# A change to a kernel

A Trainium2 kernel in raw Bass. Each change is traced through the code before it is run; then its result is given, and at the end why.

## The inputs

From the reference program:

~~~python
kernel_name = 'mk_metaformer_d4_conv_nhwc256_r4_afb31f'
~~~

The reference program's inputs, by name, type and shape:

~~~text
x: float32 [16, 16, 16, 64]
L0_conv_w1: float32 [64]
L0_conv_b1: float32 [1]
L0_conv_w2: float32 [64]
L0_conv_b2: float32 [1]
L0_conv_w3: float32 [64]
L0_conv_b3: float32 [1]
L0_ffn_attention_mask: float32 [8, 1, 1, 1024]
L0_ffn_wr: float32 [64, 1]
L0_ffn_br: float32 [1]
L0_ffn_w1: float32 [64, 256]
L0_ffn_b1: float32 [256]
L0_ffn_w2: float32 [256, 64]
L0_ffn_b2: float32 [64]
L1_conv_om_kernel: float32 [3, 3, 64, 27]
L1_conv_om_bias: float32 [27]
L1_conv_kernel: float32 [576, 64]
L1_conv_bias: float32 [64]
L1_ffn_gate_w: float32 [64, 8]
L1_ffn_gate_b: float32 [8]
L1_ffn_W1: float32 [8, 64, 128]
L1_ffn_b1: float32 [8, 128]
L1_ffn_W2: float32 [8, 128, 64]
L1_ffn_b2: float32 [8, 64]
L2_conv_W: float32 [64, 64]
L2_ffn_router_w: float32 [8, 64]
L2_ffn_w1: float32 [8, 64, 64]
L2_ffn_b1: float32 [8, 64]
L2_ffn_w2: float32 [8, 64, 64]
L2_ffn_b2: float32 [8, 64]
L3_conv_w: float32 [64, 64, 3, 3]
L3_conv_b: float32 [64]
L3_conv_u1: complex64 [64, 1, 1, 1]
L3_conv_u2: complex64 [1, 64, 1, 1]
L3_conv_u3: complex64 [1, 1, 3, 1]
L3_ffn_Wr: float32 [64, 8]
L3_ffn_br: float32 [8]
L3_ffn_ln_g: float32 [8, 64]
L3_ffn_ln_b: float32 [8, 64]
L3_ffn_W1: float32 [8, 64, 256]
L3_ffn_b1: float32 [8, 256]
L3_ffn_W2: float32 [8, 256, 64]
L3_ffn_b2: float32 [8, 64]
~~~

## The kernel

This version passes the check below. Parts that the changes do not touch are left out, as marked.

~~~python
from contextlib import ExitStack
import concourse.bass as bass
from concourse import mybir
F32 = mybir.dt.float32
F32R = mybir.dt.float32r
BF16 = mybir.dt.bfloat16
I32 = mybir.dt.int32
ALU = mybir.AluOpType
ACT = mybir.ActivationFunctionType
AX = mybir.AxisListType
P = 128
C = 64
IMG = 16
NT = 4
BLK = NT * P
PIX = IMG * IMG
E = 8
NB = 8
# ... lines 19 to 29 left out
MOE0 = {3: 0, 5: 8, 7: 16}
PAIRS = E // 2
PAIR0 = {3: 0, 5: 32, 7: 64}
STEP0 = {0: 0, 1: 4, 2: 8, 5: 16}
# ... lines 34 to 49 left out
def metaformer(nc, a, out):
    ctx = ExitStack()
    with ctx:
        def sb(name, shape, dt=F32):
            return ctx.enter_context(nc.sbuf_tensor(name, shape, dt))
        def sem(name):
            return ctx.enter_context(nc.semaphore(name))
        banks = ctx.enter_context(nc.psum_tensor("banks", [P, 8, 512], F32))
        bank = [banks[:, i, :] for i in range(8)]
        X = sb("X", [P, NB * NT, C])
# ... lines 60 to 84 left out
        euler = sb("euler", [P, NT * E])
        prio = sb("prio", [P, NT, E])
        before = sb("before", [P, 2, PIX])
# ... lines 88 to 148 left out
        Wg = {3: sb("Wg3", [P, E]), 5: sb("Wg5", [P, E]), 7: sb("Wg7", [C, E])}
        bg = {3: sb("bg3", [P, E]), 7: sb("bg7", [P, E])}
        W1_hi = {s: sb(f"W1_hi{s}", [P, n, P], F32R) for s, n in W1_SLICES.items()}
        W1_lo = {s: sb(f"W1_lo{s}", [P, n, P], F32R) for s, n in W1_SLICES.items()}
        W1 = {1: view(region, 0, (2, P)), 3: view(cwide_rows, 0, (E, P)), 5: view(cwide_rows, 1024, (E // 2, P)),
              7: sb("W1_7", [P, 2 * E, P])[:]}
        W2 = {3: sb("W2_3", [P, E, C]), 5: sb("W2_5", [P, E // 2, 2 * C]), 7: sb("W2_7", [P, 2 * E, C])}
        b1 = {3: sb("b1_3", [P, E]), 5: sb("b1_5", [P, E // 2]), 7: sb("b1_7", [P, 2 * E])}
        b2 = {3: sb("b2_3", [P, PAIRS]), 5: sb("b2_5", [P, PAIRS]), 7: sb("b2_7", [P, PAIRS])}
        wgrow = sb("wgrow", [E, C])
        lng = sb("lng", [E, 2, C])
        lngT = sb("lngT", [P, 2, E])
        hid = view(scratch, 0, (4, BLK))
        lg = sb("lg", [P, NT, E])
        ex = sb("ex", [P, NT, E])
        mx = sb("mx", [P, NT])
        sc = sb("sc", [P, NT, E])
        oh1 = sb("oh1", [P, NT, E])
        oh2 = sb("oh2", [P, NT, E])
        l2 = sb("l2", [P, NT, E])
        zz = sb("zz", [P, NT])
        m2 = sb("m2", [P, NT])
        ex2 = sb("ex2", [P, NT])
        cwf = sb("cwf", [P, NT, E])
        cw = [sb(f"cw{u}", [P, NT, 2 * E], F32R) for u in range(2)]
        cwT = sb("cwT", [2 * E, BLK], F32R)
        select = sb("select", [2 * E, PAIRS, P], F32R)
# ... lines 176 to 208 left out
        bsq = sb("bsq", [C, 2])
        asq = sb("asq", [C, 2])
        au = sb("au", [C, 2])
# ... lines 212 to 218 stand in the diff
        x0_loaded = sem("x0_loaded")
        x1_loaded = sem("x1_loaded")
        ko_loaded = sem("ko_loaded")
# ... lines 222 to 260 left out
        l2_done = sem("l2_done")
        y_ready = sem("y_ready")
        pair_copied = sem("pair_copied")
# ... lines 264 to 270 stand in the diff
        wide_psum = sem("wide_psum")
        wide_copied = sem("wide_copied")
        pair_used = sem("pair_used")
# ... lines 274 to 301 left out
        ch_act = sem("ch_act")
# ... lines 303 to 310 left out
        def bcast(ap, n):
            return row(ap).to_broadcast([n, ap.shape[0]])
# ... lines 313 to 371 left out
        def _(sp):
            sp.dma_start(X[:, 0:NT, :], x_v[:, 0:NT, :]).then_inc(x0_loaded, 16)
# ... lines 374 to 376 left out
            sp.dma_start(X[:, NT:2 * NT, :], x_v[:, NT:2 * NT, :]).then_inc(x1_loaded, 16)
            for dst, src in gate_bias_loads:
                sp.dma_start(dst, src).then_inc(bias_loaded, 16)
            for b in range(2, NB):
                sp.dma_start(X[:, NT * b:NT * b + NT, :], x_v[:, NT * b:NT * b + NT, :]).then_inc(x_loaded, 16)
# ... lines 382 to 384 left out
            with sp.Fori(0, NB) as b:
                sp.wait_ge(block_done, b + (7 * NB + 1 + CREDIT))
                sp.dma_start(out_v[:, bass.ds(b * NT, NT), :], X[:, bass.ds(b * NT, NT), :]).then_inc(stored, 16)
            sp.wait_ge(stored, 16 * NB)
        @block.gpsimd
        def _(pool):
            steps = [0]
            def link(ins):
                steps[0] += 1
                ins.then_inc(pool_step, 1)
                pool.wait_ge(pool_step, steps[0])
# ... lines 396 to 399 left out
            link(pool.memset(minus1[:], -1.0))
            link(pool.affine_select(out=ident[:], in_=ident[:], compare_op=ALU.not_equal, fill=1.0, base=0,
                                    pattern=[[-1, P]], channel_multiplier=1))
            pool.nop().then_inc(consts_ready, 1)
# ... lines 404 to 407 left out
            pool.memset(euler[:], 2.718281828459045)
# ... lines 409 to 411 left out
            def later_constants():
# ... lines 413 to 416 left out
                link(pool.iota(prio[:], [[0, NT], [-1, E]], base=E, channel_multiplier=0,
# ... lines 418 to 431 left out
                pool.nop().then_inc(consts_ready, 1)
            def add(out, x, y):
                link(pool.tensor_tensor(out, x, y, ALU.add))
            def sub(out, x, y):
                link(pool.tensor_tensor(out, x, y, ALU.subtract))
            def mul(out, x, y):
                link(pool.tensor_tensor(out, x, y, ALU.mult))
# ... lines 439 to 442 left out
            def over(v, n, axis):
                w = v.rearrange("p (o h w) -> p o h w", o=1, h=1) if axis == 0 else v.rearrange("p (o h w) -> p o h w", o=1, w=1)
                return w.to_broadcast([P, n, 3, 3])
# ... lines 446 to 456 left out
            def front():
# ... lines 458 to 462 left out
                for r2 in range(2):
                    d2 = dc[:, 0].rearrange("p r (h w) -> p r h w", h=1).to_broadcast([P, 2, 3, 3])
# ... lines 465 to 468 left out
            def seg1(n):
                pool.wait_ge(ch_act, n * 3 + 3)
# ... lines 471 to 474 left out
                mul(bsq[:], vb[:], vb[:])
                pool.nop().then_inc(ch_req, 1)
            def times_q(t):
                for r2 in range(2):
                    ins = pool.tensor_tensor(cp[0:C, r2], t[:, r2:r2 + 1, 0:TAPS].to_broadcast([C, 2, TAPS]), qv[0:C], ALU.mult)
# ... lines 480 to 486 left out
            def squares(count):
                mul(sqv[:, 0:count], dc[:, 0:count], dc[:, 0:count])
                add(sq3[:, 0:count], sqv[:, 0:count, 0], sqv[:, 0:count, 1])
                sum3(nsq[:, 0:count], sq3[:, 0:count])
            def seg2(n):
                pool.wait_ge(ch_act, n * 3 + 4)
# ... lines 493 to 496 left out
                mul(asq[:], au[:], au[:])
                pool.nop().then_inc(ch_req, 1)
                squares(2)
            def seg3(n):
                pool.wait_ge(ch_act, n * 3 + 5)
                sums = msum[:, 2 * TAPS:].rearrange("p (v r) -> p v r", r=2)
                add(nsq[:, 2:4], sums[:, :, 0], sums[:, :, 1])
                link(pool.tensor_tensor(nrm[:], nsq[:], half[:], ALU.pow))
                link(pool.tensor_scalar(scl[:, 3:4], nrm[:, 0:1], 1e-12, None, ALU.add))
                link(pool.tensor_scalar(scl[:, 0:1], scl[:, 3:4], 1e-12, nrm[:, 1:2], ALU.mult, ALU.add))
                mul(scl[:, 4:5], scl[:, 3:4], scl[:, 0:1])
                link(pool.tensor_scalar(scl[:, 5:6], scl[:, 4:5], 1e-12, nrm[:, 2:3], ALU.mult, ALU.add))
# ... lines 509 to 515 stand in the diff
                link(pool.tensor_scalar(va[:], au[:], scl[0:C, 8:9], None, ALU.mult))
                pool.nop().then_inc(ch_req, 1)
            def rewind():
                pool.sem_clear(pool_step)
                steps[0] = 0
            def sigma_start():
# ... lines 522 to 524 left out
                pool.nop().then_inc(ch_req, 1)
            def sigma_matrix():
                pool.wait_ge(ch_act, 2)
                link(pool.tensor_copy(Mm[:].rearrange("p r k -> p (r k)"), msum[:, 0:2 * TAPS]))
                rewind()
            def sigma():
                d_step()
                squares(1)
                link(pool.tensor_tensor(nrm[:, 0:1], nsq[:, 0:1], half[:, 0:1], ALU.pow))
                link(pool.tensor_scalar(scl[:, 0:1], nrm[:, 0:1], 1e-12, None, ALU.add))
                link(pool.tensor_tensor(scl[:, 1:2], nsq[:, 0:1], minus1[:, 0:1], ALU.pow))
                pool.tensor_tensor(invsig[:], scl[:, 0:1], scl[:, 1:2], ALU.mult).then_inc(sig_ready, 1)
            def prep(b, s):
# ... lines 538 to 540 left out
                pool.tensor_tensor(rstd[:], vareps[:], neghalf[:], ALU.pow).then_inc(rstd_ready, 1)
            def prep_token(b, s):
                if s == 7:
                    pool.wait_ge(var2_ready, b + 1)
                    pool.tensor_tensor(rstd[:], vareps[:], neghalf[:], ALU.pow).then_inc(rstd2_ready, 1)
# ... lines 546 to 555 stand in the diff
                    first_half = step is not None and (u == 0 or s == 2)
                    second_half = step is not None and (u == 1 or s == 2)
                    if s == 1 and first_half:
                        seg1(step)
                    if u == 0:
                        prep(i * 2 + 2 - wrap, s_next)
                    elif not wrap:
                        prep(i * 2 + 3, s)
                    elif s_next in EARLY:
# ... lines 565 to 572 stand in the diff
                        prep_token(i * 2 + 3, s)
                    elif s_next in EARLY:
                        prep_token(1, s_next)
                    if s == 2:
                        front()
                    if s != 1 and first_half:
                        seg1(step)
                    if u == 0 and s == 2:
                        rewind()
# ... lines 582 to 589 stand in the diff
                        if s == 0 or s in (1, 5) and not wrap:
                            front()
                        rewind()
                    if s == 3 and wrap and u == 1:
                        front()
                        rewind()
                    if u == 0 and s == 6:
                        split_later(i, s, wrap)
            def split(hi, raw, lo, first=None):
                link(pool.tensor_copy(hi, raw))
                pool.tensor_tensor(lo, raw, (first or hi).bitcast(F32), ALU.subtract).then_inc(split_ready, 1)
            def split_later(i, s, wrap):
# ... lines 602 to 610 left out
                if s == 6:
                    pool.wait_ge(set_vec, 4)
                    w = W1[7][:, bass.ds(i * 4, 4), :].rearrange("p (e j) h -> p e (j h)", j=2)
                    g = lngT[:, 0, bass.ds(i * 2, 2)].rearrange("p (e o) -> p e o", o=1).to_broadcast([P, 2, 2 * P])
# ... lines 615 to 617 left out
                rewind()
# ... lines 619 to 622 left out
            for s in range(8):
                if s not in EARLY:
                    if s in MOE:
                        powers(MOE0[s], s)
                    prep(1, s)
                if s == 0:
                    front()
                    rewind()
                if s == 1:
# ... lines 632 to 634 left out
                    rewind()
                if s == 6:
                    sigma()
                    rewind()
                trips(pool, s, body)
        @block.scalar
        def _(act):
# ... lines 642 to 677 left out
            def slot1(n, at):
                act.wait_ge(ch_pe, n * 3 + 3)
                for v in range(2):
                    ins = act.activation(places(T1[:], v), taps_of(at, v), ACT.Copy)
                ins.then_inc(ch_act, 1)
            def slot2(n, at):
                act.wait_ge(ch_pe, n * 3 + 4)
                for v in range(2):
                    act.activation(places(U[:, 0:1, :], v), taps_of(at, v)[:, 1:2, :], ACT.Copy, scale=-1.0)
                for v in range(2):
                    ins = act.activation(places(U[:, 1:3, :], v), taps_of(at, v), ACT.Copy)
                ins.then_inc(ch_act, 1)
            def slot3(n, at):
                act.wait_ge(ch_pe, n * 3 + 5)
                act.activation(msum[:], at[:, 280:280 + 2 * TAPS + 4], ACT.Copy).then_inc(ch_act, 1)
# ... lines 693 to 699 left out
            def gate_stage(i, s, s_next, wrap):
                for u in range(2):
# ... lines 702 to 708 left out
                    (slot1 if u == 0 else slot3)(i + STEP0[s], bank[7])
                    act.wait_ge(a_feat, b + 1)
                    act.activation(egate[:], feats[:], ACT.Exp, scale=-1.0).then_inc(a_gate, 1)
                    if u == 0:
                        slot2(i + STEP0[s], bank[7])
# ... lines 714 to 721 left out
            def topk_stage(i, s, s_next, wrap):
                for u in range(2):
# ... lines 724 to 731 left out
                    (slot1 if u == 0 else slot3)(i + STEP0[s], bank[7])
# ... lines 733 to 735 left out
                    if u == 0:
                        slot2(i + STEP0[s], bank[7])
# ... lines 738 to 770 left out
            def deform_start(s):
                for u in range(2):
                    gaps = HB[u][:].rearrange("p n (a r) -> p (n a) r", a=4)[:, :, PARTS * HALF:]
                    act.activation(gaps, ones[:, 0:1].rearrange("p (n o) -> p n o", o=1).to_broadcast([P, 4 * NT * TAPS, QUAD - PARTS * HALF]),
# ... lines 775 to 791 left out
            def deform_stage(i, s, s_next, wrap):
                for u in range(2):
                    b = i * 2 + u
                    v = 1 - u
                    more = u == 0 or not wrap
# ... lines 797 to 800 left out
                    if more:
                        hats_start(b + 1)
                    xr_out(n + 2, 2)
                    if more:
# ... lines 805 to 808 left out
                    slot1(b + STEP0[s], bank[6])
                    if more:
# ... lines 811 to 813 left out
                    if more:
# ... lines 815 to 820 left out
                    if more:
# ... lines 822 to 824 left out
                    if more:
# ... lines 826 to 828 left out
                    slot2(b + STEP0[s], bank[6])
# ... lines 830 to 832 left out
                    if more:
                        ht_out(g + 5, (5 * u + 5) % 2, 2)
                        z_out(z + 3, v, 3, v)
                    slot3(b + STEP0[s], bank[6])
                    if more:
# ... lines 838 to 842 left out
                    if not more:
                        act.preload_act_table(ACT.Gelu)
                        gelus(0, 0, s_next, (0,))
                        cw_out(MOE0[s_next], bank[7])
# ... lines 847 to 854 left out
            def cw_out(m, at):
                act.wait_ge(cw_turned, m + 1)
                act.activation(cwT[:], at[0:2 * E, :], ACT.Copy).then_inc(cwt_ready, 1)
# ... lines 858 to 865 left out
            def expert_start(s):
                if s == 3:
                    gelus(0, 0, s, (1,))
                else:
                    cw_out(MOE0[s], bank[4])
                if s == 7:
                    prep(1, s, 1)
            def expert_stage(i, s, s_next, wrap):
                units = units_of(s)
                for u in range(2):
                    m = i * 2 + (MOE0[s] + u)
                    p = i * (2 * PAIRS) + (PAIR0[s] + u * PAIRS)
                    more = u == 0 or not wrap
                    for q, unit in enumerate(units):
                        j = pair_of(s, unit[0])
                        if q == 0 or pair_of(s, units[q - 1][0]) != j:
# ... lines 882 to 893 stand in the diff
                        prep(i * 2 + 2 - wrap, s_next, 0, routed=(s == 7))
                    elif u == 1 and not wrap:
                        prep(i * 2 + 3, s, 1, routed=(s == 7))
# ... lines 897 to 901 left out
                    if more:
# ... lines 903 to 933 left out
            slot2(-1, bank[5])
            act.wait_ge(ch_pe, 2)
            act.activation(msum[:, 0:2 * TAPS], bank[5][:, 280:280 + 2 * TAPS], ACT.Copy).then_inc(ch_act, 1)
# ... lines 937 to 950 left out
        def _(pe):
# ... lines 952 to 960 left out
            def turned_weights():
                pe.transpose(bank[1][0:C, 0:E], wgrow[:], ident[0:E, 0:E])
                for j in range(2):
                    ins = pe.transpose(bank[1][0:C, E * (j + 1):E * (j + 2)], lng[:, j, :], ident[0:E, 0:E])
                ins.then_inc(set_pe, 1)
            def last_bias(half):
                pe.wait_ge(set_vec, 3)
                for c in range(half * E, (half + 1) * E):
# ... lines 969 to 980 left out
            def contract(vec, at):
                m = at[:, 280:280 + 2 * TAPS].rearrange("p (r k) -> p r k", r=2)
                pe.matmul(m, vec[:, 0:1].to_broadcast([C, P]), U[:, 0:2, 0:TAPS], start=True, stop=False)
                pe.matmul(m, vec[:, 1:2].to_broadcast([C, P]), U[:, 1:3, 0:TAPS], start=False, stop=True).then_inc(ch_pe, 1)
            def slot1(n, at, part=None):
                if part != 1:
                    pe.wait_ge(ch_req, n * 3 + 1)
                    pe.matmul(at[:, 276:277], ones[0:C, 0:P], ones[0:C, 0:1], start=True, stop=True)
                times(Ko_taps, va, at, part)
            def slot2(n, at, part=None):
                if part != 1:
                    pe.wait_ge(ch_act, n * 3 + 3)
                    pe.wait_ge(ch_req, n * 3 + 2)
                    pe.matmul(at[:, 298:300], ones[0:C, 0:P], bsq[:], start=True, stop=True)
                times(Ki, vb, at, part)
            def slot3(n, at):
                pe.wait_ge(ch_act, n * 3 + 4)
                pe.wait_ge(ch_req, n * 3 + 3)
                pe.matmul(at[:, 300:302], ones[0:C, 0:P], asq[:], start=True, stop=True)
                contract(au, at)
            def sigma_start():
# ... lines 1002 to 1004 left out
                pe.wait_ge(ch_act, 1)
# ... lines 1006 to 1010 left out
            def turn_v(b, s, u):
                if s or not isinstance(b, int) or b:
                    pe.wait_ge(vt_ready, b + NB * s)
                if s == 7 and (not isinstance(b, int) or b):
# ... lines 1015 to 1050 left out
            def gate_start(s):
# ... lines 1052 to 1057 left out
                pe.wait_ge(ch_act, 2)
# ... lines 1059 to 1070 left out
            def topk_stage(i, s, s_next, wrap):
                for u in range(2):
# ... lines 1073 to 1092 left out
                    if u == 1 and wrap:
                        pe.wait_ge(ch_act, i * 3 + (3 * STEP0[s] + 5))
# ... lines 1095 to 1168 left out
            def deform_stage(i, s, s_next, wrap):
                for u in range(2):
                    b = i * 2 + u
                    v = 1 - u
                    more = u == 0 or not wrap
# ... lines 1174 to 1194 left out
                    if more:
                        pe.wait_ge(omt_ready, b + 2)
                        turn_offsets()
                    else:
                        pe.wait_ge(vt_ready, NB * s_next + 1)
                        logits(MOE0[s_next], s_next, 0)
                    spread_on(2)
                    slot1(step, bank[6], 0)
                    if more:
                        z_next(0, 1)
                    gather(n + 1, 1, u)
                    if more:
                        pe.wait_ge(emask_ready, b + 2)
                    else:
                        pe.wait_ge(lg_ready, MOE0[s_next] + 1)
                    turn_pair(2)
                    spread_on(3)
                    slot1(step, bank[6], 1)
# ... lines 1213 to 1215 left out
                    if more:
                        z_next(1, 3)
                    gather(n + 3, 3, u)
                    pe.wait_ge(ch_act, step * 3 + 3)
# ... lines 1220 to 1228 left out
                    slot2(step, bank[6], 0)
                    if more:
# ... lines 1231 to 1233 left out
                    slot2(step, bank[6], 1)
                    gather(n + 6, 6, u)
                    spread_on(8)
                    if more:
# ... lines 1238 to 1243 left out
                    slot3(step, bank[6])
                    if more:
# ... lines 1246 to 1249 left out
                    if more:
                        spread_on(10)
                    else:
# ... lines 1253 to 1256 left out
                        turn_cw(MOE0[s_next], PAIR0[s_next], 0, bank[7])
# ... lines 1258 to 1263 left out
            def logits(m, s, u):
                for t in range(NT):
                    v = VT[u][:, t * P:(t + 1) * P] if s == 7 else tokens(u, t)
                    ins = pe.matmul(bank[7][:, E * t:E * (t + 1)], v, Wg[s][:], start=True, stop=True)
# ... lines 1268 to 1291 left out
            def turn_cw(m, p, u, at):
                pe.wait_ge(cw_ready, m + 1)
                pe.wait_ge(wide_copied, p + 1)
                for t in range(NT):
                    ins = pe.transpose(at[0:2 * E, t * P:(t + 1) * P], cw[u][:, t, :].bitcast(F32), ident[:])
# ... lines 1297 to 1310 left out
            def expert_early(s):
# ... lines 1312 to 1318 left out
                logits(MOE0[s], s, 0)
            def expert_start(s):
# ... lines 1321 to 1325 left out
                turn_cw(MOE0[s], PAIR0[s], 0, bank[4])
# ... lines 1327 to 1330 left out
            def expert_stage(i, s, s_next, wrap):
                units = units_of(s)
                for u in range(2):
                    b = i * 2 + u
                    m = b + MOE0[s]
                    p = i * (2 * PAIRS) + (PAIR0[s] + u * PAIRS)
                    more = u == 0 or not wrap
                    for q, unit in enumerate(units):
# ... lines 1339 to 1342 left out
                            first(i, u, s, units[q + 1])
                        if q == 0 and more:
                            pe.wait_ge(vt_ready, b + (NB * s + 2))
# ... lines 1346 to 1370 stand in the diff
                    if more:
                        turn_cw(m + 1, p + PAIRS, 1 - u, bank[4])
                        if s == 7:
# ... lines 1374 to 1381 left out
                    if s == 3 and not more:
# ... lines 1383 to 1463 left out
        def _(vec):
            steps = [0]
            def mark(ins):
                steps[0] += 1
                ins.then_inc(vec_step, 1)
            def settle():
                vec.wait_ge(vec_step, steps[0])
            def link(ins):
                mark(ins)
                settle()
            def rewind():
                if steps[0]:
                    settle()
                vec.sem_clear(vec_step)
                steps[0] = 0
# ... lines 1479 to 1483 left out
            def kernel_columns():
                vec.wait_ge(set_pe, 1)
                mark(vec.tensor_copy(Ki[:, 0:8, :].rearrange("i k o -> i (k o)"), bank[0][0:C, :]))
                mark(vec.tensor_copy(Ki[:, 8, :], bank[1][0:C, 0:C]))
                settle()
                vec.nop().then_inc(set_vec, 1)
            def gate_weights():
                vec.wait_ge(gate_loaded, 16 * (len(gate_loads[0]) + len(gate_loads[C])))
                for j, k in enumerate((0, 2, 3)):
                    w = gcol[:, k:k + 1].to_broadcast([P, P])
                    mark(vec.tensor_copy(rep_hi[:, j, :], w))
                settle()
                for j, k in enumerate((0, 2, 3)):
                    w = gcol[:, k:k + 1].to_broadcast([P, P])
                    mark(vec.tensor_tensor(rep_lo[:, j, :], w, rep_hi[:, j, :].bitcast(F32), ALU.subtract))
                settle()
            def constants():
                vec.wait_ge(bias_loaded, 16 * len(gate_bias_loads))
                vec.wait_ge(consts_ready, 2)
                mark(vec.tensor_tensor(fold[:], ident[:, 0:C], ident[:, C:P], ALU.add))
                one_of = [ident[0:2 * E, v * E:(v + 1) * E].rearrange("r (e o) -> r e o", o=1).to_broadcast([2 * E, E, C])
                          for v in range(2)]
                mark(vec.tensor_tensor(select[:].rearrange("r j (v c) -> r (j v) c", v=2), one_of[0], one_of[1], ALU.add))
                mark(vec.tensor_tensor(fold_quads[:], ident[0:2 * QUAD, 0:QUAD], ident[0:2 * QUAD, QUAD:2 * QUAD], ALU.add))
                mark(vec.tensor_scalar(prow_i[:, 0:1], pint[:], 4, None, ALU.logical_shift_right))
                link(vec.tensor_scalar(prow_i[:, 1:2], pint[:], IMG - 1, None, ALU.bitwise_and))
                mark(vec.tensor_scalar(place_i[:, 0:1], pint[:], HALF - 1, None, ALU.bitwise_and))
                link(vec.tensor_scalar(place_i[:, 1:2], pint[:], 2, HALF, ALU.logical_shift_right, ALU.bitwise_and))
                mark(vec.tensor_copy(prow[:], prow_i[:]))
                link(vec.tensor_copy(place[:], place_i[:]))
                link(vec.tensor_tensor(place[:, 1:2], place[:, 1:2], place[:, 0:1], ALU.add))
                for rows, j in ((slice(0, 2 * QUAD), 0), (slice(2 * QUAD, 4 * QUAD), 1)):
                    mark(vec.tensor_scalar(spread[rows, :], ramp[rows, j, :], place[rows, j:j + 1], None, ALU.is_equal))
                for j in range(2):
                    mark(vec.tensor_scalar(grid[:, j], grid[:, j], prow[:, j:j + 1], None, ALU.add))
                settle()
            def later_weights():
                vec.wait_ge(w_loaded, 16 * len(loads))
                link(vec.tensor_copy(W1_hi[1][:], W1[1]))
                vec.tensor_tensor(W1_lo[1][:], W1[1], W1_hi[1][:].bitcast(F32), ALU.subtract).then_inc(set_vec, 1)
                rewind()
            def turned_weights():
                vec.wait_ge(set_pe, 2)
                for rows in (slice(0, C), slice(C, P)):
                    mark(vec.tensor_copy(Wg[5][rows], bank[1][0:C, 0:E]))
                    mark(vec.tensor_copy(lngT[rows], bank[1][0:C, E:3 * E].rearrange("c (j e) -> c j e", j=2)))
                settle()
                vec.nop().then_inc(set_vec, 1)
# ... lines 1532 to 1600 left out
            def xblock(b):
                return X[:, bass.ds(b * NT, NT), :]
            def gate_stage(i, s, s_next, wrap):
                for u in range(2):
# ... lines 1605 to 1607 left out
                    mark(vec.tensor_reduce(rowmax[:], rows, AX.X, ALU.max))
                    mark(vec.tensor_reduce(rowmin[:], rows, AX.X, ALU.min))
                    mark(vec.tensor_scalar(x1[:], bank[4 + u][:, 0:NT], gbias[:, 1:2], None, ALU.add))
                    settle()
                    mark(vec.tensor_scalar(hi1[:], rowmax[:], gbias[:, 0:1], None, ALU.add))
                    mark(vec.tensor_scalar(lo1[:], rowmin[:], gbias[:, 0:1], None, ALU.add))
                    mark(vec.tensor_scalar(xb1[:], x1[:], gbias[:, 0:1], None, ALU.mult))
                    settle()
                    for m in range(2):
                        mark(vec.tensor_scalar(phi[:, 2 * m:2 * m + 2], x1[:, 2 * m:2 * m + 2], hi1[:, m:m + 1], None, ALU.mult))
                        mark(vec.tensor_scalar(plo[:, 2 * m:2 * m + 2], x1[:, 2 * m:2 * m + 2], lo1[:, m:m + 1], None, ALU.mult))
                    settle()
                    link(vec.tensor_tensor(phi[:], phi[:], plo[:], ALU.max))
                    vec.tensor_tensor(ebias[:], xb1[:], phi[:], ALU.subtract).then_inc(a_bias, 1)
# ... lines 1622 to 1624 left out
                    for t in range(NT):
                        m = t // 2
                        mark(vec.scalar_tensor_tensor(junk[:], bank[2 * u + 1][:, m * PIX:(m + 1) * PIX], gbias[:, 2:3],
                                                      Ex[:, t, :], ALU.add, ALU.mult, accum_out=num[:, t:t + 1]))
                        settle()
                    link(vec.reciprocal(den[:], den[:]))
# ... lines 1631 to 1633 left out
                    link(vec.reciprocal(gate[:], egate[:]))
                    for t in range(NT):
                        xt = X[:, bass.ds(b * NT + t, 1), :].rearrange("p o c -> p (o c)")
# ... lines 1637 to 1640 left out
                    rewind()
            def topk_stage(i, s, s_next, wrap):
                for u in range(2):
# ... lines 1644 to 1647 left out
                    for t in range(NT):
                        mark(vec.scalar_tensor_tensor(Ex[:, t, 0:P], wrow[:, t * P:(t + 1) * P], 1.0, ident[:],
# ... lines 1650 to 1653 left out
                    for t in range(NT):
                        w = wrow[:, (t // 2) * PIX:(t // 2 + 1) * PIX]
                        mark(vec.scalar_tensor_tensor(Ex[:, t, :], w, wcol[:, t:t + 1], before[:, t % 2, :], ALU.is_equal,
# ... lines 1657 to 1660 left out
                    mark(vec.scalar_tensor_tensor(coef[:], above[:], float(KEEP - PIX // 2), wcol[:], ALU.is_lt, ALU.mult))
# ... lines 1662 to 1665 left out
                    link(vec.tensor_tensor(tmp[:], bank[4][:, 0:NT * C].rearrange("p (t c) -> p t c", t=NT),
                                           coef[:].rearrange("p (t o) -> p t o", o=1).to_broadcast([P, NT, C]), ALU.mult))
                    vec.tensor_tensor(xblock(b), XV[:], tmp[:], ALU.add).then_inc(block_done, 1)
                    rewind()
                    vec.wait_ge(block_done, b + (NB * s + 1 + CREDIT))
            def hats_distances(b):
                vec.wait_ge(emask_ready, b + 1)
                for j in range(2):
                    for m in range(2):
                        part = slice(2 * TAPS * m, 2 * TAPS * (m + 1))
                        off = offs[:].rearrange("p t (k j) -> p (t k) j", j=2)[:, part, j:j + 1].rearrange("p (o n) e -> p o n e", o=1)
                        mark(vec.tensor_tensor(hats[:, 2 * j:2 * j + 2, part, :], grid[:, j].rearrange("p h t k g -> p h (t k) g"),
                                               off.to_broadcast([P, 2, 2 * TAPS, HALF]), ALU.add))
                settle()
                vec.nop().then_inc(dist_ready, 1)
                link(vec.tensor_scalar(mask[:], emask[:], 1.0, 0.5, ALU.add, ALU.mult))
                mark(vec.reciprocal(mask[:], mask[:]))
            def hats_masked(b):
                vec.wait_ge(hat_made, b + 1)
                settle()
                link(vec.tensor_tensor(hats[:, 0:2], hats[:, 0:2],
                                       mask[:].rearrange("p t (k o e) -> p o (t k) e", o=1, e=1).to_broadcast([P, 2, NT * TAPS, HALF]),
                                       ALU.mult))
                vec.nop().then_inc(hat_ready, 1)
            def hats_rest(g, v):
                hb = HB[v][:].rearrange("p n (a r) -> p a n r", a=4)
                vec.wait_ge(hb_ready, g + 1)
                for j in range(2):
                    q = slice(2 * j, 2 * j + 2)
                    mark(vec.tensor_tensor(rest[:, q], hats[:, q], hb[:, q, :, 0:HALF], ALU.subtract))
                settle()
                vec.nop().then_inc(hat_ready, 1)
            def hats_last(g, v):
                hb = HB[v][:].rearrange("p n (a r) -> p a n r", a=4)
                vec.wait_ge(hb_ready, g + 2)
                for j in range(2):
                    q = slice(2 * j, 2 * j + 2)
                    ins = vec.tensor_tensor(hb[:, q, :, 2 * HALF:3 * HALF], rest[:, q], hb[:, q, :, HALF:2 * HALF], ALU.subtract)
                ins.then_inc(hb_done, 1)
            def products(n, k, p):
# ... lines 1706 to 1708 left out
                xr = XR[:, k % 3, :].rearrange("p (o n) -> p o n", o=1).to_broadcast([P, 2, BLK])
                vec.tensor_tensor(S[:, k % 3], pair(p), xr, ALU.mult).then_inc(s_ready, 1)
            def deform_start(s):
# ... lines 1712 to 1721 left out
                rewind()
            def deform_stage(i, s, s_next, wrap):
                for u in range(2):
                    b = i * 2 + u
                    v = 1 - u
                    more = u == 0 or not wrap
# ... lines 1728 to 1733 left out
                    if more:
                        hats_distances(b + 1)
                    else:
                        choose(MOE0[s_next], s_next)
# ... lines 1738 to 1740 left out
                    if more:
# ... lines 1742 to 1745 left out
                    if more:
                        hats_rest(hb, v)
                    product(6)
                    if more:
                        hats_last(hb, v)
                    product(7)
# ... lines 1752 to 1759 stand in the diff
                    vec.tensor_tensor(xblock(b), xblock(b), bank[1][:, PIX:2 * PIX].rearrange("p (t c) -> p t c", t=NT),
                                      ALU.add).then_inc(block_done, 1)
                    if more:
                        product(10)
                    rewind()
                    vec.wait_ge(block_done, b + (NB * s + 1 + CREDIT))
            def wide(ap):
                return ap.rearrange("p (t o) -> p t o", o=1).to_broadcast([P, NT, E])
            def choose(m, s):
                vec.wait_ge(logits_ready, m + 1)
                raw = bank[7][:, 0:NT * E].rearrange("p (t e) -> p t e", t=NT)
                if s != 5:
                    link(vec.tensor_tensor(sc[:], raw, bg[s][:].rearrange("p (o e) -> p o e", o=1).to_broadcast([P, NT, E]),
                                           ALU.add))
                    raw = sc[:]
                link(vec.tensor_reduce(mx[:], raw, AX.X, ALU.max))
                link(vec.tensor_tensor(lg[:], raw, wide(mx[:]), ALU.subtract))
                if s == 3:
# ... lines 1778 to 1783 stand in the diff
                if s != 3:
                    vec.nop().then_inc(lg_ready, 1)
                link(vec.tensor_tensor(oh2[:], l2[:], wide(m2[:]), ALU.is_equal))
# ... lines 1787 to 1807 stand in the diff
                p = i * (2 * PAIRS) + (PAIR0[s] + u * PAIRS + j)
                vec.wait_ge(l2_done, i * (2 * per) + (CHUNK0[s] + u * per + last + 1 + 4))
                vec.wait_ge(wide_copied, p + 2)
                vec.scalar_tensor_tensor(weighted[:] if j else summed[u][:], bank[2 + j % 2][:, :], b2[s][:, j:j + 1],
                                         cwide[:, j, :], ALU.add, ALU.mult).then_inc(pair_used, 1)
                if j:
                    vec.wait_ge(pair_used, p + (PAIR_CREDIT + 1))
                    add = vec.tensor_tensor(summed[u][:], summed[u][:], weighted[:], ALU.add)
                    if j < PAIRS - 1:
                        link(add)
                    else:
# ... lines 1819 to 1825 stand in the diff
                for u in range(2):
                    b = i * 2 + u
                    m = b + MOE0[s]
                    more = u == 0 or not wrap
                    ahead(prep_stats, i, u, s, s_next, wrap)
                    if more:
                        choose(m + 1, s)
                    weight(i, 0, s, u)
# ... lines 1834 to 1846 stand in the diff
                        attention_values(0, 0)
                    ahead(prep_split, i, u, s, s_next, wrap)
                    vec.wait_ge(out_psum, m + 1)
                    vec.tensor_tensor(xblock(b), xblock(b), bank[5][:, 0:NT * C].rearrange("p (t c) -> p t c", t=NT),
                                      ALU.add).then_inc(block_done, 1)
                    rewind()
                    vec.wait_ge(block_done, b + (NB * s + 1 + CREDIT))
            def attention_norms(u):
                link(vec.tensor_tensor(tmp[:], V[u][:], V[u][:], ALU.mult))
                link(vec.tensor_reduce(ssq[:], tmp[:], AX.X, ALU.add))
                link(vec.tensor_scalar(ssq[:], ssq[:], 1e-12, None, ALU.max))
                link(vec.reciprocal(inv2[u][:], ssq[:]))
            def attention_values(b, u):
                vec.wait_ge(t_psum, b + 1)
                for m in range(2):
                    inv = inv2[u][:].rearrange("p (h m o) -> p h m o", m=2, o=1)[:, :, m].to_broadcast([P, 2, C])
# ... lines 1863 to 1865 left out
            def scale_of(u):
                return inv2[u][:].rearrange("p (t o) -> p t o", o=1).to_broadcast([P, NT, C])
            def attention_stage(i, s, s_next, wrap):
                for u in range(2):
# ... lines 1870 to 1873 left out
                    else:
                        choose(MOE0[s_next], s_next)
# ... lines 1876 to 1880 left out
                    link(vec.tensor_tensor(tmp[:].rearrange("p (m h) c -> p h m c", m=2), turned,
                                           inv2[u][:].rearrange("p (h m o) -> p h m o", m=2, o=1).to_broadcast([P, 2, 2, C]), ALU.mult))
                    vec.tensor_tensor(xblock(b), xblock(b), tmp[:], ALU.add).then_inc(block_done, 1)
                    ahead(prep_split, i, u, s, s_next, wrap)
                    rewind()
# ... lines 1886 to 1896 left out
            def conv_stage(i, s, s_next, wrap):
# ... lines 1898 to 1901 left out
                ahead(prep_split, i, 0, s, s_next, wrap)
                ahead(prep_stats, i, 1, s, s_next, wrap)
                conv_scaled(b + 1, 1)
# ... lines 1905 to 1911 stand in the diff
                else:
                    ahead(prep_norm, i, 1, s, s_next, wrap)
                    conv_added(b, 0)
                    ahead(prep_split, i, 1, s, s_next, wrap)
                    conv_added(b + 1, 1)
                rewind()
# ... lines 1918 to 1924 left out
            rewind()
            for s, stage in enumerate((gate_stage, topk_stage, deform_stage, expert_stage, attention_stage,
# ... lines 1927 to 1931 left out
                else:
# ... lines 1933 to 1936 left out
                    if s < 2:
# ... lines 1938 to 1941 left out
                        rewind()
# ... lines 1943 to 1965 left out
~~~

## The check

Each version is built for the chip and then run in the instruction-level simulator with its race detector on. The run must end, and the outputs must be finite and agree with the reference within bounds. A version can fail by a data race, a semaphore race, a deadlock, NaN or inf, wrong values, a read of memory that it has not written, or a refusal by the build. The simulator fills memory that was never written with NaN and refuses most reads of bytes that still belong to an earlier tile. The race detector takes semaphore waits and drains, with what follows from them, as order. Queue order serves between TensorE's matmuls and transposes, except in the row-tile case below; on another engine it does not order a compute instruction's write after an earlier compute instruction's read, whatever the distance. It also counts as data races, when nothing orders them, two engines on one PSUM bank and 32-partition quadrant, reads included; two matmuls from different row tiles of one tiling mode into one bank and quadrant; and two Pool instructions in which different Q7 cores both read or both write the same 16 partitions, the cores being counted from each operand's start partition. A wait on an engine's compute instruction covers its earlier compute instructions. Most reads of SBUF or PSUM bytes last written under another tensor's name are refused, padding included.

## Change 1, to the kernel above

~~~diff
--- before.py
+++ after.py
@@ -212,7 +212,7 @@
         nsq = sb("nsq", [P, 4])
         nrm = sb("nrm", [P, 4])
         half = sb("half", [P, 4])
-        minus1 = sb("minus1", [P, 3])
+        minus1 = sb("minus1", [P, NT])
         scl = sb("scl", [P, 12])
         invsig = sb("invsig", [P, 1])
         x_loaded = sem("x_loaded")
@@ -264,7 +264,7 @@
         pair_turned = sem("pair_turned")
         logits_ready = sem("logits_ready")
         lg_ready = sem("lg_ready")
-        ex_ready = sem("ex_ready")
+        oh_ready = sem("oh_ready")
         cw_ready = sem("cw_ready")
         cw_turned = sem("cw_turned")
         cwt_ready = sem("cwt_ready")
@@ -509,7 +509,7 @@
                 mul(scl[:, 6:7], scl[:, 4:5], scl[:, 5:6])
                 link(pool.tensor_scalar(scl[:, 1:2], scl[:, 6:7], 1e-12, nrm[:, 3:4], ALU.mult, ALU.add))
                 mul(scl[:, 2:3], scl[:, 1:2], scl[:, 5:6])
-                link(pool.tensor_tensor(scl[:, 7:10], scl[:, 0:3], minus1[:], ALU.pow))
+                link(pool.tensor_tensor(scl[:, 7:10], scl[:, 0:3], minus1[:, 0:3], ALU.pow))
                 pool.tensor_scalar(Mm[:].rearrange("p r k -> p (r k)"), msum[:, 0:2 * TAPS], scl[:, 9:10], None, ALU.mult)
                 pool.tensor_scalar(vc[:, 0], dc[:, 1, 0], scl[:, 7:8], None, ALU.mult)
                 pool.tensor_scalar(vc[:, 1], dc[:, 1, 1], scl[:, 7:8], -1.0, ALU.mult, ALU.mult)
@@ -546,10 +546,27 @@
             def powers(m, s):
                 pool.wait_ge(lg_ready, m + 1)
                 if s == 3:
-                    pool.tensor_tensor(ex[:].rearrange("p t e -> p (t e)"), euler[:],
-                                       lg[:].rearrange("p t e -> p (t e)"), ALU.pow).then_inc(ex_ready, 1)
+                    link(pool.tensor_tensor(ex[:].rearrange("p t e -> p (t e)"), euler[:],
+                                       lg[:].rearrange("p t e -> p (t e)"), ALU.pow))
                 else:
-                    pool.tensor_tensor(ex2[:], euler[:, 0:NT], m2[:], ALU.pow).then_inc(ex_ready, 1)
+                    link(pool.tensor_tensor(ex2[:], euler[:, 0:NT], m2[:], ALU.pow))
+            def weigh(m, s, u):
+                wide = zz[:].rearrange("p (t o) -> p t o", o=1).to_broadcast([P, NT, E])
+                pool.wait_ge(oh_ready, m + 1)
+                if s == 3:
+                    add(oh1[:], oh1[:], oh2[:])
+                    mul(oh1[:], oh1[:], ex[:])
+                    add(ex[:, :, 0:4], ex[:, :, 0:4], ex[:, :, 4:8])
+                    add(ex[:, :, 0:2], ex[:, :, 0:2], ex[:, :, 2:4])
+                    add(zz[:], ex[:, :, 0], ex[:, :, 1])
+                else:
+                    mul(oh2[:], oh2[:], ex2[:].rearrange("p (t o) -> p t o", o=1).to_broadcast([P, NT, E]))
+                    add(oh1[:], oh1[:], oh2[:])
+                    link(pool.tensor_scalar(zz[:], ex2[:], 1.0, None, ALU.add))
+                link(pool.tensor_tensor(zz[:], zz[:], minus1[:], ALU.pow))
+                mul(cwf[:], oh1[:], wide)
+                link(pool.tensor_copy(cw[u][:, :, 0:E], cwf[:]))
+                pool.tensor_tensor(cw[u][:, :, E:2 * E], cwf[:], cw[u][:, :, 0:E].bitcast(F32), ALU.subtract).then_inc(cw_ready, 1)
             def body(i, s, s_next, wrap):
                 for u in range(2):
                     step = None if s not in STEP0 else i * 2 + (STEP0[s] + u) if s == 2 else i + STEP0[s]
@@ -565,8 +582,11 @@
                         prep(1, s_next)
                     if s in MOE and (u == 0 or not wrap):
                         powers(i * 2 + (MOE0[s] + u + 1), s)
+                        weigh(i * 2 + (MOE0[s] + u + 1), s, 1 - u)
+                        rewind()
                     if u == 1 and wrap and s_next in (5, 7):
                         powers(MOE0[s_next], s_next)
+                        weigh(MOE0[s_next], s_next, 0)
                     if u == 0:
                         prep_token(i * 2 + 2 - wrap, s_next)
                     elif not wrap:
@@ -582,8 +602,10 @@
                         split_later(i, s, wrap)
                     if u == 1 and wrap and s == 2:
                         powers(MOE0[3], 3)
-                    if first_half and (s != 5 or wrap) or s == 5 and u == 1 and not wrap:
+                    if first_half:
                         seg2(step)
+                    if u == 1 and wrap and s == 2:
+                        weigh(MOE0[3], 3, 0)
                     if second_half:
                         seg3(step)
                     if second_half:
@@ -882,12 +904,10 @@
                             wide_out(p + j, j)
                         if q + 1 < len(units):
                             gelus(i, u, s, units[q + 1])
-                        if s in STEP0 and (u, q) == ((0, 1) if wrap else (0, 2)):
-                            slot1(i + STEP0[s], bank[6])
-                        if s in STEP0 and (u, q) == ((0, 3) if wrap else (1, 1)):
+                        if s in STEP0 and q == 0:
+                            (slot1 if u == 0 else slot3)(i + STEP0[s], bank[6])
+                        if s in STEP0 and u == 0 and q == 2:
                             slot2(i + STEP0[s], bank[6])
-                        if s in STEP0 and (u, q) == ((1, 1) if wrap else (1, 2)):
-                            slot3(i + STEP0[s], bank[6])
                         if s == 7 and more and not (wrap and u == 0) and q == 5:
                             prep_router(i * 2 + (u + 2), s, u)
                     if u == 0 and s_next < 8:
@@ -1346,25 +1366,16 @@
                             pe.wait_ge(lg_ready, m + 1)
                             logits(m + 1, s, 1 - u)
                         second(i, u, s, q)
-                        if s in STEP0 and not wrap:
-                            if u == 0 and q in (1, 2):
-                                slot1(i + STEP0[s], bank[6], q - 1)
-                            if u == 1 and q in (0, 1):
-                                slot2(i + STEP0[s], bank[6], q)
-                            if u == 1 and q == 2:
-                                slot3(i + STEP0[s], bank[6])
-                        if s in STEP0 and wrap:
-                            if (u, q) == (0, 1):
-                                slot1(i + STEP0[s], bank[6])
-                            if (u, q) == (0, 3):
-                                slot2(i + STEP0[s], bank[6])
-                            if (u, q) == (1, 1):
+                        if s in STEP0 and q == 0:
+                            if not more:
                                 pe.wait_ge(vt_ready, NB * (s + 1) + 1)
-                                slot3(i + STEP0[s], bank[6])
+                            (slot1 if u == 0 else slot3)(i + STEP0[s], bank[6])
+                        if s in STEP0 and u == 0 and q == 2:
+                            slot2(i + STEP0[s], bank[6])
                         if s == 7 and q == 5:
                             prep_ahead(turn_v, i, u, s, s_next, wrap)
                     if s in STEP0:
-                        pe.wait_ge(ch_act, i * 3 + (3 * STEP0[s] + (5 if u else 4 if wrap else 3)))
+                        pe.wait_ge(ch_act, i * 3 + (3 * STEP0[s] + (4 if u == 0 else 5)))
                     if s != 7 and not (s == 3 and u == 1 and wrap):
                         prep_ahead(turn_v, i, u, s, s_next, wrap)
                     prep_ahead(turn_xn, i, u, s, s_next, wrap)
@@ -1752,8 +1763,6 @@
                     product(8)
                     if more:
                         product(9)
-                    else:
-                        weigh(MOE0[s_next], s_next, 0)
                     vec.wait_ge(s_used, n + (TAPS + 3))
                     vec.tensor_scalar(yt[:], bank[1][:, 0:PIX], kcb[:], None, ALU.add).then_inc(yt_ready, 1)
                     vec.wait_ge(y_turned, b + 1)
@@ -1778,6 +1787,8 @@
                     vec.nop().then_inc(lg_ready, 1)
                 link(vec.scalar_tensor_tensor(sc[:], lg[:], 0.0, prio[:], ALU.is_equal, ALU.mult))
                 link(vec.tensor_reduce(mx[:], sc[:], AX.X, ALU.max))
+                if not isinstance(m, int) or m:
+                    vec.wait_ge(cw_ready, m)
                 link(vec.tensor_tensor(oh1[:], sc[:], wide(mx[:]), ALU.is_equal))
                 link(vec.scalar_tensor_tensor(l2[:], oh1[:], -1e30, lg[:], ALU.mult, ALU.add))
                 link(vec.tensor_reduce(m2[:], l2[:], AX.X, ALU.max))
@@ -1787,21 +1798,7 @@
                 link(vec.tensor_tensor(sc[:], oh2[:], prio[:], ALU.mult))
                 link(vec.tensor_reduce(mx[:], sc[:], AX.X, ALU.max))
                 link(vec.tensor_tensor(oh2[:], sc[:], wide(mx[:]), ALU.is_equal))
-            def weigh(m, s, u):
-                vec.wait_ge(ex_ready, m + 1)
-                if s == 3:
-                    mark(vec.tensor_reduce(zz[:], ex[:], AX.X, ALU.add))
-                    link(vec.tensor_tensor(oh1[:], oh1[:], oh2[:], ALU.add))
-                    mark(vec.reciprocal(zz[:], zz[:]))
-                    link(vec.tensor_tensor(oh1[:], oh1[:], ex[:], ALU.mult))
-                else:
-                    mark(vec.tensor_scalar(zz[:], ex2[:], 1.0, None, ALU.add))
-                    link(vec.tensor_tensor(oh2[:], oh2[:], wide(ex2[:]), ALU.mult))
-                    mark(vec.reciprocal(zz[:], zz[:]))
-                    link(vec.tensor_tensor(oh1[:], oh1[:], oh2[:], ALU.add))
-                link(vec.tensor_tensor(cwf[:], oh1[:], wide(zz[:]), ALU.mult))
-                link(vec.tensor_copy(cw[u][:, :, 0:E], cwf[:]))
-                vec.tensor_tensor(cw[u][:, :, E:2 * E], cwf[:], cw[u][:, :, 0:E].bitcast(F32), ALU.subtract).then_inc(cw_ready, 1)
+                vec.nop().then_inc(oh_ready, 1)
             def weight(i, j, s, u):
                 per = MOE[s]
                 last = max(c for c in range(per) if pair_of(s, c) == j)
@@ -1819,7 +1816,6 @@
                         add.then_inc(sum_ready, 1)
             def expert_start(s):
                 if s == 5:
-                    weigh(MOE0[s], s, 0)
                     last_bias()
                 rewind()
             def expert_stage(i, s, s_next, wrap):
@@ -1834,13 +1830,9 @@
                     if s == 5:
                         link(vec.tensor_tensor(xblock(b), xblock(b), V[u][:], ALU.add))
                     ahead(prep_values, i, u, s, s_next, wrap)
-                    if more and s != 3:
-                        weigh(m + 1, s, 1 - u)
                     weight(i, 1, s, u)
                     ahead(prep_token, i, u, s, s_next, wrap)
                     weight(i, 2, s, u)
-                    if more and s == 3:
-                        weigh(m + 1, s, 1 - u)
                     weight(i, 3, s, u)
                     if s == 3 and not more:
                         attention_norms(0)
@@ -1905,7 +1897,6 @@
                 if wrap:
                     choose(MOE0[s_next], s_next)
                     conv_added(b, 0)
-                    weigh(MOE0[s_next], s_next, 0)
                     conv_added(b + 1, 1)
                     ahead(prep_norm, i, 1, s, s_next, wrap)
                     ahead(prep_split, i, 1, s, s_next, wrap)
~~~

### Trace

1. The diff, in order.
- `minus1` grows from [P, 3] to [P, NT] = [P, 4], and the `pow` in `seg3` takes `minus1[:, 0:3]`.
- Semaphore `ex_ready` becomes `oh_ready`.
- `powers` now goes through `link`, so it adds to `pool_step` and no longer signals Vector.
- A new Pool `weigh` touches `oh1`, `oh2`, `ex`, `ex2`, `zz`, `cwf` and `cw[u]`, waits on `oh_ready`, and increments `cw_ready`.
- The Pool `body` calls `weigh` in three places. One is followed directly by `rewind()`.
- `seg2` moves to `first_half` for every s.
- ScalarE and TensorE place the s = 5 slots at (u, q) = (0, 0), (0, 2) and (1, 0), on `bank[6]`, with new `ch_act` end values.
- Vector loses `weigh` at all its call sites. `choose` gains a `cw_ready` wait and a final `oh_ready` increment.

2. `minus1` and operand legality. `pool.memset(minus1[:], -1.0)` fills all four columns and is linked. `zz` [P, 4] against `minus1` [P, 4] matches. `sigma` reads only column 0. Every operand of the new `weigh` is in SBUF, so the rule that GpSimd cannot access PSUM is kept. Writing F32R with a Pool `tensor_copy` and then subtracting is the form that `split` already uses. This closes.

3. Arithmetic of `weigh`. For s = 3, `oh1` becomes (oh1+oh2)*ex before `ex` is folded 8 to 4 to 2, and `zz` is the sum of the last two columns. That is the full sum over E = 8. For s = 5 and 7, `oh2` is scaled by `ex2`, added to `oh1`, and `zz` = 1 + ex2. Both agree with the removed Vector code.

4. Can Vector overwrite `lg` while Pool still reads it? `choose(m+1)` writes `lg` before its new `cw_ready` wait. Its first line is `vec.wait_ge(logits_ready, m + 1)` with m replaced by m+1. TensorE issues `logits(m+1)` in block m, after `turn_cw` for block m at the end of block m-1, and that one does `pe.wait_ge(cw_ready, m + 1)`. The (m+1)th increment of `cw_ready` is the end of Pool's `weigh` for m, which follows the linked `powers`. The read of `lg` is therefore ordered before the write.

5. Are `oh1`, `oh2`, `m2`, `cwf` safe across blocks? `choose(m)` does `vec.wait_ge(cw_ready, m)` before its first write to `oh1`, and `m2` and `oh2` are written later still. Pool's next write of `cwf` follows an `oh_ready` wait that sits behind this `cw_ready` wait. The final unlinked subtract is covered.

6. Could `cw[u]` be overwritten before TensorE has turned it? Pool writes `cw[1-u]` for m+1 after `oh_ready` reaches m+2. Vector reaches that only after block m-1's `weight` calls, whose `wide_copied` waits come after `turn_cw` of m-1, the last reader of that buffer. This holds.

7. Is there a cycle between Pool's new wait and the s = 5 slots? In block u = 0, Pool runs `powers`, `weigh(m+1)`, then `seg1`. `weigh` needs `choose(m+1)`, which needs `logits(m+1)`. TensorE issues `logits` at q = 0 before `second` and before `slot1`, and only `slot1` waits for `seg1`. Nothing circular appears here.

8. The count behind `link`: `steps[0] += 1`, `ins.then_inc(pool_step, 1)`, `pool.wait_ge(pool_step, steps[0])`. The value waited for is fixed when the code is emitted. A body run as a runtime loop therefore needs, for the waits ahead of its first clear, the same semaphore value at entry on every trip, and it must match the Python `steps[0]` at emission. Which call sites keep that?
- s = 2, wrap, u = 1: `powers(0, 3)`, `seg2`, `weigh`, `seg3`, then the `second_half` branch ends in `rewind()`. Stage 3 is entered with 0.
- s = 3: `powers`, `weigh`, `rewind()` in each block. At the wrap with u = 1 come `front()` and `rewind()`. Stage 4 is entered with 0.
- s = 4, wrap, u = 1, s_next = 5: `powers(MOE0[5], 5)` gives 1 link. `weigh(MOE0[5], 5, 0)` gives mul, add, tensor_scalar, pow, mul and tensor_copy, 6 links. `steps[0]` = 7 and `pool_step` = 7.

9. Does anything clear those 7 before stage 5's loop? Stage 4 is not in `STEP0`, so `second_half` is false and its `rewind()` is not emitted. The other rewinds in the body ask for s = 2, s = 3 or s = 6. In the outer loop, rewinds stand only under `s == 0`, `s == 1` and `s == 6`. A `powers` call for a stage outside `EARLY` would only add to the count. `trips(pool, s, body)` is given the engine, the stage and the body, not the closure `rewind`. Its definition is left out, so how many trips are unrolled is not shown. The `isinstance(b, int)` tests and `bass.ds(i * 4, 4)` show that i may be a register.

10. Stage 5 by hand, four trips of two blocks, the last with wrap. The loop body is emitted with `steps[0]` = 7. In u = 0 the first visible link is `powers`, which waits for `pool_step >= 8`.
- Trip 0: `pool_step` goes 7 to 8 and passes. `weigh` waits for 9 through 14, and `rewind()` clears to 0. Then `seg1` and `seg2` count from 0. In u = 1, `powers`, `weigh` and `rewind()` run, then `seg3`, `front()` and `rewind()`. `pool_step` is 0 at the end.
- Trip 1: the same instruction raises `pool_step` from 0 to 1 and waits for 8. Pool is the only engine seen to increment `pool_step`, and it is blocked in that wait.
Pool stays there. `cw_ready` stops, so TensorE's `turn_cw` and Vector's `choose` stop behind it.

11. Was step 10 already true before the change? No: `powers` then incremented `ex_ready` with no link, and `weigh` was on Vector, so stage 4's wrap left `pool_step` alone. The cause is the new linked calls. Stage 6 to 7 repeats the pattern: `split_later` rewinds in u = 0, then u = 1 at the wrap adds 7 with no `rewind()`, and stage 7's loop would hang likewise.

12. The slots moved for s = 5. `ch_act` reaches base+4 after slots 1 and 2 in u = 0, and base+5 after `slot3`. The waits `4 if u == 0 else 5` agree, and Pool's `seg2` in u = 0 feeds `slot2` in u = 0. For `not more`, `vt_ready` is awaited before `slot3` uses `bank[6]`. No fault is seen.

13. Weighing. The data orders in steps 4 to 6 close through `cw_ready` and `logits_ready`. The missing `rewind()` after the `s_next in (5, 7)` pair leaves 7 in the count at entry to a runtime loop whose later trips start at 0. If stage 5 runs as such a loop, the hang is met on its second trip on every schedule. A fully unrolled stage would escape it. The forecast is a deadlock.

Verdict before the run: it deadlocks (chance of passing: 7 in 100).

### Result

The version deadlocked.

~~~text
DeadlockException: Deadlock detected!
simulate(): machine quiescent with 35 timeline(s) still parked — deadlock:
  core 0 I-1411: parked on SemWait { wait: SyncWait { sync_type: semaphore, id: 110, ant_name: Some("pool_step"), wait_mode: sem_ge_imm, wait_value: Some(8), wait_reg: None }, receive_overhead_ns: 8 }
  core 0 I-2864: parked on SemWait { wait: SyncWait { sync_type: semaphore, id: 183, ant_name: Some("ch_pe"), wait_mode: sem_ge_reg, wait_value: None, wait_reg: Some("Activation_tmp_2861") }, receive_overhead_ns: 8 }
  core 0 I-5338: parked on SemWait { wait: SyncWait { sync_type: semaphore, id: 182, ant_name: Some("ch_req"), wait_mode: sem_ge_reg, wait_value: None, wait_reg: Some("PE_tmp_5335") }, receive_overhead_ns: 29 }
[cut]
~~~

## Trying a fix

Steps 8 to 11 found this. I-1411 is parked on `pool_step` with `wait_value` 8: stage 4's wrap leaves 7, so stage 5's `powers` asks for 8. Stage 7 repeats the slip, and one `rewind()` behind the shared `s_next in (5, 7)` pair mends both. The message is cut.

~~~diff
--- before.py
+++ after.py
@@ -588,4 +588,5 @@
                         powers(MOE0[s_next], s_next)
                         weigh(MOE0[s_next], s_next, 0)
+                        rewind()
                     if u == 0:
                         prep_token(i * 2 + 2 - wrap, s_next)
~~~

Stages 5 and 7 are now emitted and entered with `pool_step` and `steps[0]` at 0, so the wait becomes 1 on every trip. The clear follows the wait of the last link, and the unlinked final subtract signals only `cw_ready`, so no increment is lost. The remaining risk is a fault the hang hid, such as an order among the moved s = 5 slots on `bank[6]` or in left-out lines. The visible waits close, so a pass is likely. Chance of passing: 82 in 100.

The patched version passed the check.

The run confirms that `rewind()` behind the `s_next in (5, 7)` pair ends the hang, and no fault showed behind it, though the patched version was not run on a chip. The patch cures the fault and gives up no part of the change; it adds only a clear, no wait. The one line serves both borders. That stage 7 would hang without it rests on the code, for no run tested that border alone.

## Why change 1 failed

The rule comes from the code: a wait emitted once in a repeated body, ahead of the body's first clear, with its value fixed when the code is emitted and on a count that the body clears and starts again, needs the same semaphore value at every entry. Before the change stage 4's wrap kept it, since `powers` had no link and `weigh` ran on Vector. A chip would hang too, since the code clears the semaphore to 0 and its one visible source then raises it only to 1 (not run).

The trace in hindsight. Step 10 decided it.

Its tail is false: "TensorE's `turn_cw` and Vector's `choose` stop behind it". TensorE parks earlier, on `ch_req`, before the block's `turn_cw`. `choose(m+1)` can finish, because `logits` is issued at q = 0 and its `cw_ready` wait needs only the previous `weigh`.

Step 7's "only `slot1` waits for `seg1`" has the order backwards. `seg1` waits for `ch_act` at `n * 3 + 3`, which ScalarE's `slot1` supplies, and `slot2` at q = 2 waits for the `ch_req` increment of `seg1`. The blocked TensorE wait is thus likely that of `slot2`. The step's finding of no cycle stands.

Step 12's "Pool's `seg2` in u = 0 feeds `slot2` in u = 0" is false. `seg1` writes `bsq`, which `slot2` reads. `seg2` waits for `ch_act` at `n * 3 + 4`, which ScalarE's `slot2` supplies, and writes `asq`, which TensorE's `slot3` reads.

Step 9's "ask for s = 2, s = 3 or s = 6" omits the `rewind()` under `s in MOE`; stage 4 is not among those. Step 8's "in each block" for s = 3 is too wide: under `u == 0 or not wrap` the last block skips `powers`, `weigh` and that `rewind()`. Stage 4 is still entered with 0.

Steps 9 and 10 rested on the left-out `trips`; the result settles that stage 5 repeats one emitted wait. Step 11's second hang, at stage 7, is not run; the patched version's `rewind()` removes it.

To carry over. When instructions that advance a build-time step counter are added before or inside a runtime loop, check that the count at loop entry equals the count at the end of each trip.
